# A change to a kernel

A Trainium2 kernel in raw Bass for eight cores. Each change is traced through the code before it is run; then its result is given, and at the end why.

## The inputs

From the reference program:

~~~python
kernel_name = 'mk_prb_d1_jaxref_2048_7d9f79'
def setup_inputs(seed: int = 0):
    np.random.seed(seed)
    _w = jnp.asarray
    def _L0_attn_setup():
        import jax, jax.numpy as jnp
        import numpy as np
        C = 8.0
        B, S, D = (4, 4096, 2048)
        key = jax.random.key(seed)
        k1, k2, k3, k4 = jax.random.split(key, 4)
        x = jax.random.normal(k1, (B, S, D), dtype=jnp.float32)
        std = 1.0 / np.sqrt(D)
        Wa = jax.random.normal(k2, (D, D), dtype=jnp.float32) * std
        Wx = jax.random.normal(k3, (D, D), dtype=jnp.float32) * std
        ba = jnp.zeros((D,), dtype=jnp.float32)
        bx = jnp.zeros((D,), dtype=jnp.float32)
        u = jax.random.uniform(k4, (D,), minval=0.9, maxval=0.999, dtype=jnp.float32)
        Lam = -jnp.log(u ** (-1.0 / C) - 1.0)
        return {'x': x, 'Wa': Wa, 'Wx': Wx, 'ba': ba, 'bx': bx, 'Lam': Lam}
    _L0_attn_in = _L0_attn_setup()
    def _L0_ffn_setup():
        import jax, jax.numpy as jnp
        import numpy as np
        RANK = 64
        SCALING = 1.0 / RANK
        TEMPERATURE = 1.0
        key = jax.random.key(seed)
        k_x, k_a, k_b, k_w = jax.random.split(key, 4)
        B_, S, D = (4, 2048, 2048)
        E, R, O = (8, RANK, 2048)
        x = jax.random.normal(k_x, (B_, S, D), dtype=jnp.float32)
        A = jax.random.normal(k_a, (E, R, D), dtype=jnp.float32) * (1.0 / np.sqrt(D))
        Bw = jax.random.normal(k_b, (E, O, R), dtype=jnp.float32) * 0.02
        Wr = jax.random.normal(k_w, (E, D), dtype=jnp.float32) * (1.0 / np.sqrt(D))
        br = jnp.zeros((E,), dtype=jnp.float32)
        return {'x': x, 'A': A, 'B': Bw, 'Wr': Wr, 'br': br}
    _L0_ffn_in = _L0_ffn_setup()
    _d = {
        "L0_attn_x": _L0_attn_in["x"],
        "L0_attn_Wa": _L0_attn_in["Wa"],
        "L0_attn_Wx": _L0_attn_in["Wx"],
        "L0_attn_ba": _L0_attn_in["ba"],
        "L0_attn_bx": _L0_attn_in["bx"],
        "L0_attn_Lam": _L0_attn_in["Lam"],
        "L0_ffn_A": _L0_ffn_in["A"],
        "L0_ffn_B": _L0_ffn_in["B"],
        "L0_ffn_Wr": _L0_ffn_in["Wr"],
        "L0_ffn_br": _L0_ffn_in["br"],
    }
    _x0 = _d["L0_attn_x"]
    _d["L0_attn_x"] = jax.random.normal(jax.random.fold_in(jax.random.key(seed), 1), (8, 2048, 2048), dtype=_x0.dtype)
    del _x0
    return _d
~~~

## The kernel

This version passes the check below. Parts that the changes do not touch are left out, as marked.

~~~python
import numpy as np
from contextlib import ExitStack
import concourse.bass as bass
import concourse.mybir as mybir
from concourse.bass_utils import run_bass_kernel_spmd
F32 = mybir.dt.float32
BF16 = mybir.dt.bfloat16
F16 = mybir.dt.float16
AF = mybir.ActivationFunctionType
ALU = mybir.AluOpType
AX = mybir.AxisListType.X
S = 2048
D = 2048
EPS = 1e-5
XS = 128.0
class Sem:
    def __init__(self, handle, name, marks, known):
        self.h = handle
        self.n = 0
        self.known = known
        self.at = marks.setdefault(name, {})
    def up(self, *key, by=1):
        self.n += by
        self.at[key] = self.n
        return self.h
    def __getitem__(self, key):
        key = key if isinstance(key, tuple) else (key,)
        return self, self.at[key] if self.known else self.at.get(key, 0)
class Eng:
    def __init__(self, e):
        self.e = e
        self.met = {}
    def wait_ge(self, *marks):
        for sem, v in marks:
            if self.met.get(id(sem), 0) < v:
                self.met[id(sem)] = v
                self.e.wait_ge(sem.h, v)
UNITS = 16
NR = 4
LA = 3
EU = (-2, -1)
XCOMBO = {"P1": 0, "P6": 1, "P7": 2, "P4": 3, "P2": 4, "P5": 5, "P3": 6}
SOURCE = {"P1": "A11", "P2": "A12", "P6": "S2", "P5": "S1", "P7": "S3",
          "P3": "S4", "P4": "A22"}
XD, WB, YB0 = 16, 6, 7
MADE = {"T1": (5, (("B12", 1), (0, -1))), "T3": (2, ((6, 1), ("B12", -1))),
        "T2": (1, ((2, 1), (0, 1))), "X3": (3, ((4, 1), (1, -1)))}
def items():
    out = [(0, u, n) for n in ("P1", "P2") for u in EU]
    for c in range(2):
        out += [(c, u, n) for n in ("P6", "P5", "P7", "P3", "P4") for u in EU]
        out += [(c, 0, "P1"), (c, 0, "P2")]
        for u in range(UNITS):
            y, last = u % 2 == 1, u == UNITS - 1
            out.append((c, u, "P6"))
            out += [(c, u, "H0")] if y else []
            out.append((c, u, "P5"))
            out += [(c, u, "H1")] if y else []
            out.append((c, u, "P7"))
            out += [(c, u, "H2")] if y else []
            out += [] if last else [(c, u + 1, "P1")]
            out += [(c, u, "H3")] if y else []
            out.append((c, u, "P3"))
            out += [(1, -2, "P1")] if last and c == 0 else []
            out.append((c, u, "P4"))
            if not last:
                out.append((c, u + 1, "P2"))
            elif c == 0:
                out += [(1, -2, "P2"), (1, -1, "P1"), (1, -1, "P2")]
    return out
ITEMS = items()
NP = len(ITEMS)
AT = {it: q for q, it in enumerate(ITEMS)}
# ... lines 74 to 92 left out
ROLE = roles()
GATED = [(0, 0), (0, 1), (1, 0), (1, 1), (0, 2), (0, 3), (1, 2), (1, 3)]
SPLITS = ((0, (0, 4)), (3, (6,)), (0, (5, 3)), (2, (2, 1)))
def extras():
    before, after = {}, {}
    def put(where, q, *step):
        where.setdefault(q, []).append(step)
    for c in range(2):
        put(before, AT[c, -1, "P7"], "router", c, 0)
        put(before, AT[c, -1, "P3"], "gates", c, 0)
        put(before, AT[c, -2, "P4"], "router", c, 1)
        q = AT[c, 0, "P1"]
        put(before, q, "gates", c, 1)
        for n in range(8):
            put(after, q + n - 1, "rows", c, n)
            put(before, q + n, "gated", c, n)
        for hp in range(8):
            put(after, AT[c, 2 * hp, "P6"], "bt load", c, hp)
    q = AT[0, 1, "P1"]
    for n in range(32):
        put(before, q + n * 6 // 7, "later load", n)
        put(after, q + n * 6 // 7 + 1, "later sum", n)
    put(after, q + 28, "roots")
    for hh, q in ((0, q + 29), (1, q + 79)):
        put(after, q, "diagonals", hh)
        put(before, q + 1, "spread", hh, 0)
        put(before, q + 2, "spread", hh, 1)
        put(before, q + 3, "land", 8 * hh)
        for kt in range(8):
            r, s = q + 5 + 6 * kt, 8 * hh + kt
            for k in range(4):
                put(after, r + k, "build", s, k)
            put(before, r + 2, "keep", s, 0)
            put(before, r + 2, "keep", s, 1)
            put(before, r + 4, "keep", s, 2)
            put(before, r + 4, "keep", s, 3)
            if kt < 7:
                put(before, r + 4, "land", s + 1)
    last = UNITS - 1
    for name, parts in (("P1", ((0, 0),)), ("P2", ((4, 0),)), ("P6", ((1, 0), (1, 1))),
                        ("P5", ((5, 0),)), ("H1", ((0, 1), (5, 1))), ("P7", ((2, 0), (2, 1))),
                        ("H2", ((4, 1),)), ("P3", ((6, 0), (6, 1))), ("P4", ((3, 0), (3, 1)))):
        for j, h in parts:
            put(after, AT[0, last, name] + 1, "reload", j, h)
    return before, after
def plan():
    steps = []
    add = steps.append
    before, after = extras()
    def item(q, combine=True, prep=True):
        if combine:
            add(("combine", q + LA + 1))
        steps.extend(before.get(q, ()))
        add(("product", q))
        if prep:
            add(("prep", q + LA))
        steps.extend(after.get(q, ()))
        add(("post", q))
    add(("constants",))
    for tb in range(2):
        for n in range(XD):
            add(("x load", tb, n))
    for name in ("A11", "A12"):
        for u in EU:
            add(("load", 0, u, name))
    for u in EU:
        for name in ("A21", "A22"):
            add(("load", 0, u, name))
    add(("mean", 0))
    for n in range(XD):
        add(("centre", 0, n))
    add(("scale", 0))
    add(("mean", 1))
    for kt in range(8):
        add(("norm", 0, kt))
    for n in range(XD):
        add(("centre", 1, n))
    add(("prep", 0))
    for kt in range(8, 16):
        add(("norm", 0, kt))
    add(("prep", 1))
    add(("scale", 1))
    add(("norm", 1, 0))
    add(("norm", 1, 8))
    item(0, False, False)
    add(("prep", 2))
    item(1, False, False)
    for kt in range(9):
        if kt < 7:
            add(("norm", 1, kt + 1))
            add(("norm", 1, kt + 9))
        for name, k in (("T1", kt), ("T2", kt - 1), ("T3", kt), ("X3", kt - 1)):
            if 0 <= k < 8:
                add(("made", name, k))
        if kt == 2:
            add(("prep", 3))
        if kt == 4:
            add(("combine", 4))
        if kt == 6:
            add(("combine", 5))
            add(("prep", 4))
    item(2, False)
    for q in range(3, NP):
        item(q)
    return steps
def program(marks, known):
    nc = bass.Bass("TRN2", target_bir_lowering=False)
    def din(name, shape, dt=F32):
        return nc.dram_tensor(name, shape, dt, kind="ExternalInput").ap()
    xin = din("x", [S, D])
    xT = din("xT", [D, S])
    wu = din("wu", [18, 4, 128, 1024])
# ... lines 205 to 213 left out
    out = nc.dram_tensor("out", [D, S], F32, kind="ExternalOutput").ap()
    hgd = nc.dram_tensor("hgd", [2, 4, 128, 2048], BF16, kind="Internal").ap()
    xd = nc.dram_tensor("xd", [7, 128, 8, 2, 512], F16, kind="Internal").ap()
    top = ExitStack()
    def sem(name):
        return Sem(top.enter_context(nc.semaphore(name)), name, marks, known)
    def sb(name, shape, dt=F32):
        return top.enter_context(nc.sbuf_tensor(name, shape, dt))
    ident = sb("identf", [128, 128])
    ones = sb("onesf", [128, 128])
# ... lines 224 to 249 left out
    ring = [sb(f"ring{j}", [128, 2048], BF16) for j in range(NR)]
# ... lines 251 to 255 left out
    bank = [top.enter_context(nc.psum_tensor(f"pb{j}", [128, 512], F32))
            for j in range(8)]
    cst_in = sem("cst_in")
# ... lines 259 to 261 left out
    x_in = [[sem(f"x_in{tb}_{n}") for n in range(16)] for tb in range(2)]
# ... lines 263 to 271 left out
    pe_stat, pe_made, pe_spread, pe_gate, pe_prod, pe_y = (
        sem(n) for n in ("pe_stat", "pe_made", "pe_spread", "pe_gate", "pe_prod", "pe_y"))
    act_x, act_g, act_w, act_r = (sem(n) for n in ("act_x", "act_g", "act_w", "act_r"))
    pool_x, pool_g, pool_w = (sem(n) for n in ("pool_x", "pool_g", "pool_w"))
    dve_s, dve_x, dve_g, dve_w, dve_r = (
        sem(n) for n in ("dve_s", "dve_x", "dve_g", "dve_w", "dve_r"))
    steps = plan()
    def ks(kt):
        return slice(kt * 128, kt * 128 + 128)
    def tcols(c, tb):
        return slice(c * 1024 + tb * 512, c * 1024 + tb * 512 + 512)
    def half(t, j):
        return t[:, j * 512:j * 512 + 512]
    def xc(j, kt, lo=False):
        o = kt * 1024 + (512 if lo else 0)
        return xs[j][:, o:o + 512]
    def x32(j, kt):
        return xs[j][:, kt * 1024:kt * 1024 + 1024].bitcast(F32)
    def source(tb, n):
        return ch[n][:] if tb else x32(1 if n < 8 else 3, n % 8)
    wb = [w[:] for w in wf] + [aux[:], btb[:].bitcast(F32)]
    auxh = [half(aux, o) for o in range(2)]
    T = [half(pa, i) for i in range(5)]
    BMT = T[0]
    DIAG = [[pa[:, 512 + 512 * w + 128 * i:640 + 512 * w + 128 * i] for i in range(4)]
            for w in range(2)]
    LT = [pa[:, 512 + 256 * i:768 + 256 * i] for i in range(4)]
    PAIR = [pa[:, 1536 + 512 * i:2048 + 512 * i].bitcast(F16).rearrange(
        "p (s w n) -> p s w n", s=2, w=2) for i in range(2)]
    sign16 = T[4].bitcast(BF16)
    SIGN = {1: sign16[:, 256:384], -1: sign16[:, 384:512]}
    MB, VB, TMPB = (4, 6), (5, 7), (4, 6, 5)
    RB, GB = (4, 5), (6, 7)
    C_, SCB, YB = 3, 2, (4, 5, 6, 7)
    S1B, S2B, XSB = ch[0], ch[1], ch[13]
    AB, IB, SB = [ch[j] for j in (2, 3, 4, 5)], [ch[j] for j in (6, 6, 7, 8)], ch[9:13]
    HT = {(0, 0): T[0], (1, 0): T[1], (0, 1): T[2], (1, 1): T[3], (2, 1): ch[6][:],
          (3, 1): ch[7][:], (2, 0): ch[8][:], (3, 0): ch[9][:]}
    LG, GX = (ch[10], ch[11]), (ch[12], ch[13])
    SG = [ch[14][:].bitcast(BF16), ch[15][:].bitcast(BF16)]
    def rt(c, hp, blk):
        j = blk if c or hp == 7 else blk % 2
        return (ch[14][:], ch[15][:], T[3], T[4])[j], rt_in[j]
    def rt_before(c, hp, blk):
        if hp == 0 and c == 0:
            return gating_done(0)
        if hp == 0:
            return gating_done(1)
        if c == 0 and hp == 7 and blk >= 2:
            return kept(15)
        return (dve_r["out", c, hp - 1, blk if c else 2 + blk % 2],)
    def wr_view(o):
        return bass.AP(wrhl, o, [[512, 128], [32, 16], [1, 8]])
    wr_src = bass.AP(pa, 4 * 512, [[2816, 128], [8, 16], [1, 8]])
    def tiles(first, step, n=2):
        return bass.AP(pa, 512 + 256 * first, [[2816, 128], [256 * step, n], [1, 256]])
    all_tiles = bass.AP(pa, 512, [[2816, 128], [512, 2], [256, 2], [1, 256]])
    all_means = bass.AP(pa, 0, [[2816, 128], [256, 2], [0, 2], [1, 256]])
    all_scales = bass.AP(bank[SCB], 0, [[512, 128], [256, 2], [0, 2], [1, 256]])
    def split_source(m):
        first, slots = SPLITS[m]
        return tiles(first, 1, len(slots))
    def split_into(m, w):
        return PAIR[m % 2][:, 0:len(SPLITS[m][1]), w, :]
    def kept(s):
        return [pair_out[m % 2][n][s, m] for m in (2, 3) for n in range(2)]
    def g4(t):
        return bass.AP(t, 0, [[32, 128], [8, 4], [1, 8]])
    def g4b(t):
        return bass.AP(t, 0, [[4, 128], [1, 4], [0, 8]])
    def g4s(t, o):
        return bass.AP(t, o, [[32, 128], [8, 4]])
    def hilo(q):
        r = ring[q % NR]
        return r[:, 0:1024], r[:, 1024:2048]
    def split_of(c, j, kt):
        if c:
            return (slot_in[j][kt // 4][j],)
        return act_x["hi", j, kt], (pool_x if j in (0, 4, 6, "B12") else dve_x)["lo", j, kt]
    def weight_of(q):
        return act_w["hi", q], pool_w["lo", q]
    def used(q):
        return (pe_y if ITEMS[q][2][0] == "H" else pe_prod)[q]
    def gating_done(c):
        return (act_g["hi", c, 7], pool_g["lo", c, 7], hg_out[0][c, 6], hg_out[1][c, 7],
                pe_gate["rows", c, 7], dve_g["gated", c, 7])
    def before(c, hp):
        return (c, hp - 1) if hp else (c - 1, 7)
    def weight_source(c, u, name):
        src = SOURCE[name]
        if src[0] == "A":
            again = u < 0 and src == "A22"
            return (wb_in[ROLE[c, u][src]]["again" if again else src, c, u],)
        return (dve_w[src, c, u],)
    NAME = {j: name for name, j in XCOMBO.items()}
    def sync_program(sync):
        q = Eng(sync)
        def load(c, u, name, key=None):
            r = ROLE[c, u][name]
            blk = ("A11", "A12", "A21", "A22").index(name)
            sync.dma_start(wb[r], wu[u + 2, blk]).then_inc(
                wb_in[r].up(key or name, c, u, by=16), 16)
        def residual(c, hp, blk):
            t, t_in = rt(c, hp, blk)
            sync.dma_start(t, xT[ks(hp + 8 * (blk // 2)), tcols(c, blk % 2)]).then_inc(
                t_in.up(c, hp, blk, by=16), 16)
        def store(c, hp, blk):
            q.wait_ge(dve_r["out", c, hp, blk])
            sync.dma_start(out[ks(hp + 8 * (blk // 2)), tcols(c, blk % 2)],
                           SB[blk][:]).then_inc(y_out[blk].up(c, hp, by=16), 16)
        def prep(i):
            if i >= NP:
                return
            c, u, name = ITEMS[i]
            n, s, last = u + 1, i % NR, u == UNITS - 1
            if name[0] == "H":
                kb = int(name[1])
                q.wait_ge(used(i - NR), *[hg_out[m % 2][c, m] for m in range(8)
                                          if GATED[m][1] == kb])
                sync.dma_start(ring[s][:], hgd[c, kb]).then_inc(hg_in[s].up(i, by=16), 16)
            elif u < 0:
                if name == "P5":
                    q.wait_ge(*weight_of(i))
                    load(c, u, "A22", "again")
                elif name == "P7":
                    q.wait_ge(*weight_of(i))
                    load(c, 0, "A21" if n == 0 else "A12")
                elif name == "P3" and n < 0:
                    q.wait_ge(*weight_of(i))
                    load(c, 0, "A22")
                elif name == "P3":
                    q.wait_ge(*weight_of(AT[c, -1, "P6"]), dve_w["S4", c, -1])
                    load(c, 0, "A11")
            elif last and c == 1:
# ... lines 406 to 409 left out
            elif name == "P5":
                q.wait_ge(*weight_of(i))
                load(1, -2, "A12") if last else load(c, n, "A11")
            elif name == "P7":
                q.wait_ge(dve_w["S3", c, u], dve_w["S2", c, u], *weight_of(AT[c, u, "P1"]))
                load(1, -1, "A11") if last else load(c, n, "A12")
                q.wait_ge(*weight_of(i))
                load(1, -1, "A12") if last else load(c, n, "A21")
            elif name == "P3":
                q.wait_ge(dve_w["S4", c, u], *weight_of(AT[c, u, "P6"]))
                load(1, -2, "A21") if last else load(c, n, "A22")
                if last:
                    q.wait_ge(*weight_of(i))
                    load(1, -2, "A22")
            elif name == "P4" and last:
                q.wait_ge(*weight_of(i))
                load(1, -1, "A21")
        def post(i):
            c, u, name = ITEMS[i]
            hp, last = u // 2, u == UNITS - 1
# ... lines 430 to 523 left out
    def tensor_program(tensor):
# ... lines 525 to 541 left out
        def y(i):
# ... lines 543 to 546 left out
            for o in range(2):
# ... lines 548 to 550 left out
                for tb in range(2):
# ... lines 552 to 562 left out
                    if kb == 3:
                        mm.then_inc(pe_y.up("y", c, hp, blk), 1)
            if kb == 3:
                pe_y.at[i,] = pe_y.n
            else:
                mm.then_inc(pe_y.up(i), 1)
        def bank_before(c, u, name):
            if name == "P6":
# ... lines 571 to 587 left out
            return dve_r["add", c, u - 1, "P3"] if name == "P2" else dve_r["add", c, u, "P2"]
        def product(i):
            c, u, name = ITEMS[i]
            if name[0] == "H":
# ... lines 592 to 599 left out
            j = XCOMBO[name]
            q.wait_ge(*weight_of(i))
            free = bank_before(c, u, name)
            if free:
                q.wait_ge(free)
            for kt in range(8):
                q.wait_ge(*split_of(c, j, kt))
                for n, (w, lo_x) in enumerate(((hi, False), (hi, True), (lo, False))):
                    mm = tensor.matmul(bank[b][:], w[:, ks(kt)], xc(j, kt, lo_x),
                                       start=(start and kt == 0 and n == 0),
                                       stop=(stop and kt == 7 and n == 2),
                                       skip_group_check=True)
            mm.then_inc(pe_prod.up(i), 1)
        made, earlier_made = 0, {}
        for step in steps:
            k, a = step[0], step[1:]
            if k == "mean":
                tb = a[0]
                q.wait_ge(cst_in["ones"])
                for n in range(XD):
                    q.wait_ge(x_in[tb][n]["x"])
                    mm = tensor.matmul(bank[MB[tb]][:], ones[:], source(tb, n), start=(n == 0),
                                       stop=(n == XD - 1), skip_group_check=True)
                mm.then_inc(pe_stat.up("mean", tb), 1)
            elif k == "centre":
                tb, n = a
                q.wait_ge(act_x["square", tb, n])
                tensor.matmul(bank[VB[tb]][:], ones[:], T[n % 4], start=(n == 0),
                              stop=(n == XD - 1), skip_group_check=True).then_inc(
                    pe_stat.up("square", tb, n), 1)
            elif k == "made":
                name, kt = a
                b = TMPB[made % 3]
                if made < 3:
                    q.wait_ge((dve_x["centred", 0, 15], dve_x["centred", 1, 15],
                               dve_x["norm", 0, 15])[made], dve_x["signs"])
                else:
                    q.wait_ge(*earlier_made[made % 3])
                j, terms = MADE[name]
                for n, (src, sign) in enumerate(terms):
                    q.wait_ge(*split_of(0, src, kt))
                    s = 1 if src == "B12" else src
                    for lo in (False, True):
                        mm = tensor.matmul(bank[b][:], SIGN[sign], xc(s, kt, lo),
                                           start=(n == 0 and not lo),
                                           stop=(n == len(terms) - 1 and lo),
                                           skip_group_check=True)
                mm.then_inc(pe_made.up(name, kt), 1)
                earlier_made[made % 3] = split_of(0, j, kt)
                made += 1
            elif k == "spread":
                hh, w = a
                q.wait_ge(dve_x["diagonals", hh], cst_in["ones"])
                if w:
                    q.wait_ge(act_x["spread", hh])
                else:
                    q.wait_ge(dve_x["n", 7] if hh else dve_r["add", 0, -2, "P3"])
                for i in range(4):
                    mm = tensor.matmul(bank[SCB][:, ks(i)], ones[:], DIAG[w][i],
                                       start=True, stop=True, skip_group_check=True)
                mm.then_inc(pe_spread.up(hh, w), 1)
            elif k == "router":
                router(*a)
            elif k == "gates":
# ... lines 664 to 667 left out
                for j in range(4):
                    mm = tensor.matmul(bank[GB[tb]][:, j * 8:j * 8 + 8], LG[tb][:, ks(j)],
                                       selr[:], start=True, stop=True, skip_group_check=True)
                mm.then_inc(pe_gate.up("logits", c, tb), 1)
            elif k == "gated":
                c, n = a
                q.wait_ge(dve_g["rows", c, n])
                q.wait_ge(dve_g["gated", c, n - 2] if n > 1 else dve_g["lt", c, n])
                for j in range(4):
                    mm = tensor.matmul(bank[GB[n % 2]][:, ks(j)], GX[n % 2][:, ks(j)], ident[:],
                                       start=True, stop=True, skip_group_check=True)
                mm.then_inc(pe_gate.up("rows", c, n), 1)
            elif k == "product":
                product(*a)
    def scalar_program(scalar):
        q = Eng(scalar)
        def split(j, kt, src):
            scalar.activation(xc(1 if j == "B12" else j, kt), src, AF.Copy).then_inc(
                act_x.up("hi", j, kt), 1)
        def sig(c, u, blk, src, bias, ht):
            dst = (IB if u % 2 else AB)[blk]
            scalar.activation(dst[:], src, AF.Sigmoid, bias=bias[:, ht:ht + 1],
                              scale=1.0 / XS).then_inc(act_r.up("sig", c, u, blk), 1)
        def copy(i):
            c, u, name = ITEMS[i]
            q.wait_ge(pe_prod[i])
            if u < 0:
# ... lines 695 to 702 left out
                elif name == "P4":
                    q.wait_ge(*split_of(0, 3, 7))
            else:
                dst, v, last = {"P1": (S1B, u - 1, "P7"), "P6": (S2B, u - 1, "P3"),
# ... lines 707 to 710 left out
                elif c:
                    q.wait_ge(dve_r["add", 0, 15, last])
            scalar.activation(dst, bank[u % 2][:], AF.Copy).then_inc(
                act_r.up("copy", c, u, name), 1)
        def post(i):
            c, u, name = ITEMS[i]
            if name in ("P1", "P6", "P7") or (u < 0 and name == "P4"):
# ... lines 718 to 749 left out
            if not isx and name in ("P5", "P3"):
# ... lines 751 to 754 left out
                else:
                    q.wait_ge(*weight_of(AT[c, -1, "P4"]))
                scalar.activation(btb[:, o * 1024:o * 1024 + 512], auxh[o], AF.Copy).then_inc(
                    act_w.up("bt", c, hp, o), 1)
            if name == "P4":
# ... lines 760 to 771 left out
        def pair(s, m):
            q.wait_ge(dve_x[("n", s) if m < 2 else ("X3", s)])
            if m > 1:
                q.wait_ge(*[pair_out[m % 2][n][s, m - 2] for n in range(len(SPLITS[m - 2][1]))])
            elif s:
                q.wait_ge(*[pair_out[m][n][s - 1, m + 2] for n in range(2)])
            scalar.activation(split_into(m, 0), split_source(m), AF.Copy).then_inc(
                act_x.up("pair", s, m), 1)
        made = 0
        for step in steps:
            k, a = step[0], step[1:]
            if k == "constants":
# ... lines 784 to 789 left out
                q.wait_ge(act_x["e"])
                scalar.activation(lam[:], cng[:], AF.Ln, bias=1.0).then_inc(act_x.up("ln"), 1)
                q.wait_ge(act_x["ln"])
                scalar.activation(cng[:], lam[:], AF.Copy, scale=-8.0).then_inc(
                    act_x.up("decay"), 1)
                q.wait_ge(wr_in["wr"], dve_x["router zero"])
                scalar.activation(wr_view(0), wr_src, AF.Copy).then_inc(act_x.up("router"), 1)
            elif k == "centre":
                tb, n = a
                q.wait_ge(dve_x["centred", tb, n])
                if n >= 4:
                    q.wait_ge(pe_stat["square", tb, n - 4])
                elif tb:
                    q.wait_ge(pe_stat["square", 0, 12 + n])
                scalar.activation(T[n % 4], source(tb, n), AF.Square).then_inc(
                    act_x.up("square", tb, n), 1)
            elif k == "scale":
                tb = a[0]
                q.wait_ge(pe_stat["square", tb, XD - 1], dve_x["eps"])
                scalar.activation(bank[VB[tb]][:], bank[VB[tb]][:], AF.Sqrt,
                                  bias=epsb[:, 1:2], scale=1.0 / XS ** 2).then_inc(
                    act_x.up("root", tb), 1)
            elif k == "norm":
                tb, n = a
                q.wait_ge(dve_x["norm", tb, n])
                kt = n % 8
                if tb == 1 and n < 8:
                    q.wait_ge(*split_of(0, 0, kt))
                split((0 if n < 8 else 4) if tb == 0 else ("B12" if n < 8 else 6), kt,
                      source(tb, n))
            elif k == "made":
                name, kt = a
                j = MADE[name][0]
                q.wait_ge(pe_made[name, kt])
                if name == "X3":
                    q.wait_ge(*split_of(0, 4, kt))
                split(j, kt, bank[TMPB[made % 3]][:])
                made += 1
            elif k == "roots":
# ... lines 829 to 833 left out
            elif k == "spread":
                hh, w = a
                if w == 0:
                    q.wait_ge(pe_spread[hh, 0])
                    if hh:
                        q.wait_ge(dve_x["n", 7])
                    scalar.activation(BMT, bank[SCB][:], AF.Copy).then_inc(
                        act_x.up("spread", hh), 1)
            elif k == "build":
# ... lines 843 to 849 left out
            elif k == "router":
# ... lines 851 to 854 left out
                else:
                    q.wait_ge(*split_of(0, 3, 7))
                scalar.activation(LG[tb][:], bank[RB[tb]][:], AF.Copy).then_inc(
                    act_g.up("logits", c, tb), 1)
            elif k == "gates":
# ... lines 860 to 890 left out
    def vector_program(vector):
        q = Eng(vector)
        def add(i):
            c, u, name = ITEMS[i]
            if u < 0:
                e = u + 2
                t = {"P2": T[e], "P7": ch[6 + e][:], "P3": T[2 + e]}[name]
                q.wait_ge(pe_prod[AT[c, u, "P5"] if name == "P7" else i],
                          act_r["copy", c, u, {"P2": "P1", "P7": "P7", "P3": "P6"}[name]])
                vector.tensor_tensor(t, t, bank[2 + e][:], ALU.add).then_inc(
                    dve_r.up("add", c, u, name), 1)
                return
            isx = u % 2
            s, b, blk = {"P2": (S1B, C_, 0), "P7": (S1B, C_, 3), "P3": (S2B, C_, 1)}[name]
            dst = (IB if isx else AB)[blk]
            hp = u // 2
            q.wait_ge(pe_prod[AT[c, u, "P5"] if name == "P7" else i],
                      act_r["copy", c, u, {"P2": "P1", "P7": "P7", "P3": "P6"}[name]])
            if isx and hp == 0:
                q.wait_ge(*gating_done(c))
            if isx and name == "P3":
                q.wait_ge(dve_r["scan", c, hp, 0])
            elif hp > 0 or c:
                q.wait_ge(dve_r["scan", *before(c, hp), 1 if isx and name == "P2" else blk])
            vector.tensor_tensor(dst[:], s[:], bank[b][:], ALU.add).then_inc(
                dve_r.up("add", c, u, name), 1)
# ... lines 917 to 961 left out
        def finish(c, hp, blk):
            sf = SB[blk]
            t, t_in = rt(c, hp, blk)
            q.wait_ge(pe_y["y", c, hp, blk], dve_r["scan", c, hp, blk | 1])
            if blk % 2 and c == 0:
                q.wait_ge(dve_r["carry", hp + 8 * (blk // 2)])
            vector.tensor_tensor(sf[:], sf[:], bank[YB[blk]][:], ALU.add).then_inc(
                dve_r.up("y", c, hp, blk), 1)
            q.wait_ge(dve_r["y", c, hp, blk], t_in[c, hp, blk])
            vector.tensor_tensor(sf[:], sf[:], t, ALU.add).then_inc(
                dve_r.up("out", c, hp, blk), 1)
        def post(i):
            c, u, name = ITEMS[i]
            hp, isx = u // 2, u % 2
# ... lines 976 to 1008 left out
        def combine(i):
            if i >= NP:
                return
            c, u, name = ITEMS[i]
            r = ROLE[c, u]
            a11, a12, a21, a22, s1, s2 = (
                wb[r[n]] for n in ("A11", "A12", "A21", "A22", "S1", "S2"))
            def s3():
                q.wait_ge(dve_w["S1", c, u], wb_in[r["A11"]]["A11", c, u])
                vector.tensor_tensor(a21, a11, a21, ALU.subtract).then_inc(
                    dve_w.up("S3", c, u), 1)
            if name == "P6":
                q.wait_ge(wb_in[r["A21"]]["A21", c, u], wb_in[r["A22"]]["A22", c, u])
                if u > 0:
                    q.wait_ge(*weight_of(AT[c, u - 1, "P3"]))
                elif u == 0:
                    q.wait_ge(*weight_of(AT[c, -1, "P3"]))
                vector.tensor_tensor(s1, a21, a22, ALU.add).then_inc(
                    dve_w.up("S1", c, u), 1)
                if u < 0:
                    s3()
                    q.wait_ge(dve_w["S3", c, u], *weight_of(AT[c, u, "P1"]))
                elif u > 0:
                    q.wait_ge(*weight_of(AT[c, u - 1, "P4"]))
                else:
                    q.wait_ge(*weight_of(AT[c, -2, "P4"]))
                q.wait_ge(dve_w["S1", c, u], wb_in[r["A11"]]["A11", c, u])
                vector.tensor_tensor(s2, s1, a11, ALU.subtract).then_inc(
                    dve_w.up("S2", c, u), 1)
            elif name == "P7" and u >= 0:
                s3()
            elif name == "P3":
                q.wait_ge(dve_w["S2", c, u], *weight_of(AT[c, u, "P2"]))
                vector.tensor_tensor(a12, a12, s2, ALU.subtract).then_inc(
                    dve_w.up("S4", c, u), 1)
        def build(s, kk):
            if kk == 0:
                hh = s // 8
                q.wait_ge(land_in[0]["land", s], land_in[1]["land", s], act_x["spread", hh])
                vector.tensor_tensor(all_tiles, all_tiles, all_means, ALU.subtract).then_inc(
                    dve_x.up("c", s), 1)
                q.wait_ge(dve_x["c", s], pe_spread[hh, 1])
                vector.tensor_tensor(all_tiles, all_tiles, all_scales, ALU.mult).then_inc(
                    dve_x.up("n", s), 1)
            elif kk == 2:
                q.wait_ge(dve_x["n", s], act_x["pair", s, 0], pool_x["pair", s, 0])
                vector.tensor_tensor(tiles(0, 2), tiles(2, 1), tiles(0, 2), ALU.subtract
                                     ).then_inc(dve_x.up("T1 T3", s), 1)
                q.wait_ge(dve_x["T1 T3", s], act_x["pair", s, 1], pool_x["pair", s, 1])
                vector.tensor_tensor(LT[3], LT[3], LT[0], ALU.subtract).then_inc(
                    dve_x.up("T2", s), 1)
                q.wait_ge(dve_x["T2", s])
                vector.tensor_tensor(LT[1], LT[1], LT[3], ALU.subtract).then_inc(
                    dve_x.up("X3", s), 1)
        def stats(tile, piece, src, *key):
            if piece == 0 and tile:
                q.wait_ge(dve_s["aggr", tile - 1])
            vector.bn_stats(st6[:, 6 * piece:6 * piece + 6], src).then_inc(dve_s.up(*key), 1)
            if piece == 3:
                q.wait_ge(dve_s[key])
                vector.bn_aggr(mv[:, 2 * tile:2 * tile + 2], st6[:]).then_inc(
                    dve_s.up("aggr", tile), 1)
        made = 0
        for step in steps:
            k, a = step[0], step[1:]
            if k == "constants":
# ... lines 1075 to 1077 left out
                q.wait_ge(id_in["ident"])
                vector.tensor_copy(SIGN[1], ident[:]).then_inc(dve_x.up("sign"), 1)
                vector.tensor_scalar(SIGN[-1], ident[:], -1.0, None, ALU.mult).then_inc(
                    dve_x.up("signs"), 1)
                q.wait_ge(wr_in["wr"], act_x["router"])
                vector.tensor_tensor(wr_view(8), wr_src, wr_view(0), ALU.subtract).then_inc(
                    dve_x.up("router"), 1)
            elif k == "centre":
                tb, n = a
                q.wait_ge(pe_stat["mean", tb])
                v = source(tb, n)
                vector.tensor_tensor(v, v, bank[MB[tb]][:], ALU.subtract).then_inc(
                    dve_x.up("centred", tb, n), 1)
            elif k == "scale":
                tb = a[0]
                q.wait_ge(act_x["root", tb])
                vector.reciprocal(bank[VB[tb]][:], bank[VB[tb]][:]).then_inc(
                    dve_x.up("scale", tb), 1)
            elif k == "norm":
                tb, n = a
                q.wait_ge(dve_x["scale", tb], act_x["square", tb, n])
                v = source(tb, n)
                vector.tensor_tensor(v, v, bank[VB[tb]][:], ALU.mult).then_inc(
                    dve_x.up("norm", tb, n), 1)
            elif k == "made":
                name, kt = a
                j = MADE[name][0]
                q.wait_ge(pe_made[name, kt], act_x["hi", j, kt])
                if name == "X3":
                    q.wait_ge(*split_of(0, 4, kt))
                vector.tensor_tensor(xc(j, kt, True), bank[TMPB[made % 3]][:], xc(j, kt),
                                     ALU.subtract).then_inc(dve_x.up("lo", j, kt), 1)
                made += 1
            elif k == "later sum":
# ... lines 1112 to 1114 left out
            elif k == "diagonals":
                hh = a[0]
                if hh:
                    q.wait_ge(*[done["pair", 7, m] for m in (2, 3) for done in (act_x, pool_x)])
                else:
                    q.wait_ge(act_x["sd", 1])
# ... lines 1121 to 1135 left out
            elif k == "rows":
# ... lines 1137 to 1144 left out
                else:
                    q.wait_ge(*split_of(0, 3, 7))
                vector.tensor_copy(GX[n % 2].rearrange("p (j e r) -> p j e r", j=4, e=2), gv
                                   ).then_inc(dve_g.up("rows", c, n), 1)
            elif k == "gated":
                c, n = a
                tb, kb = GATED[n]
                u, name = ((-2, "P2"), (-1, "P2"), (-2, "P3"), (-1, "P3"), (-2, "P4"), (-1, "P4"),
                           (-2, "P7"), (-1, "P7"))[n]
                q.wait_ge(act_r["copy", c, u, "P4"] if name == "P4" else dve_r["add", c, u, name])
                q.wait_ge(pe_gate["rows", c, n])
                vector.tensor_tensor(HT[kb, tb], HT[kb, tb], bank[GB[n % 2]][:], ALU.mult
# ... lines 1157 to 1161 left out
    def gates(vector, q, c, tb):
# ... lines 1163 to 1168 left out
        q.wait_ge(dve_g["mx", c, tb])
        vector.tensor_tensor(g4(g_ls), g4(g_lt), g4b(g_mx), ALU.subtract).then_inc(
            dve_g.up("ls", c, tb), 1)
        q.wait_ge(act_g["exp", c, tb])
# ... lines 1173 to 1195 left out
        q.wait_ge(dve_g["c", c, tb])
        vector.scalar_tensor_tensor(g_g[tb][:], g_pr[:], 1.0 / (64.0 * XS), g_c1[:], ALU.mult,
                                    ALU.mult).then_inc(dve_g.up("gates", c, tb), 1)
    def pool_program(pool):
        q = Eng(pool)
        def less(dst, src, hi, mark, *key_of):
            pool.tensor_tensor(dst, src, hi, ALU.subtract).then_inc(mark.up(*key_of), 1)
        for step in steps:
            k, a = step[0], step[1:]
            if k == "norm":
                tb, n = a
                kt = n % 8
                j = (0 if n < 8 else 4) if tb == 0 else ("B12" if n < 8 else 6)
                s = 1 if j == "B12" else j
                q.wait_ge(dve_x["norm", tb, n], act_x["hi", j, kt])
                less(xc(s, kt, True), source(tb, n), xc(s, kt), pool_x, "lo", j, kt)
            elif k == "build":
                s, kk = a
                for m in {1: (0, 1), 3: (2, 3)}.get(kk, ()):
                    q.wait_ge(act_x["pair", s, m])
                    less(split_into(m, 1), split_source(m), split_into(m, 0), pool_x,
                         "pair", s, m)
            elif k == "gated":
                c, n = a
                tb, kb = GATED[n]
                sg = SG[n % 2]
                q.wait_ge(act_g["hi", c, n])
                if n >= 2:
                    q.wait_ge(hg_out[n % 2][c, n - 2])
                less(half(sg, 1), HT[kb, tb], half(sg, 0), pool_g, "lo", c, n)
            elif k == "prep":
# ... lines 1227 to 1230 left out
                hi, lo = hilo(i)
                q.wait_ge(*weight_source(c, u, name), act_w["hi", i])
                if i >= NR:
                    q.wait_ge(used(i - NR))
# ... lines 1235 to 1244 left out
    with nc.Block("all") as blk:
        @blk.sync
        def _(sync):
            sync_program(sync)
        @blk.tensor
        def _(tensor):
            tensor_program(tensor)
        @blk.scalar
        def _(scalar):
            scalar_program(scalar)
        @blk.vector
        def _(vector):
            vector_program(vector)
        @blk.gpsimd
        def _(gpsimd):
            pool_program(gpsimd)
    top.close()
    return nc
def build_nc():
    marks = {}
    program(marks, False)
    return program(marks, True)
def _prep_shared(inputs):
# ... lines 1268 to 1270 left out
    A = np.asarray(inputs["L0_ffn_A"], f32)
    B = np.asarray(inputs["L0_ffn_B"], f32)
# ... lines 1273 to 1277 left out
    def tiles(W):
        v = W.reshape(2, -1, 128, 2, 8, 128)
        return v.transpose(1, 0, 3, 5, 4, 2).reshape(-1, 4, 128, 1024)
# ... lines 1281 to 1287 left out
    return {
# ... lines 1289 to 1295 left out
        "brb": np.ascontiguousarray(np.tile(br.reshape(1, 8), (128, 4))),
# ... lines 1297 to 1300 left out
def kernel(**inputs):
    x = np.asarray(inputs["L0_attn_x"], np.float32)
    shared = _prep_shared(inputs)
    nc = build_nc()
    in_maps = [dict(shared, x=np.ascontiguousarray(x[c]),
                    xT=np.ascontiguousarray(x[c].T)) for c in range(8)]
    res = run_bass_kernel_spmd(nc, in_maps, core_ids=list(range(8)))
    outp = np.empty((8, S, D), np.float32)
    for c, r in enumerate(res.results):
        outp[c] = np.asarray(r["out"]).T
    return outp
~~~

## The check

Each version is built for the chip and then run in the instruction-level simulator with its race detector on. The run must end, and the outputs must be finite and agree with the reference within bounds. A version can fail by a data race, a semaphore race, a deadlock, NaN or inf, wrong values, a read of memory that it has not written, or a refusal by the build. The simulator fills memory that was never written with NaN and refuses most reads of bytes that still belong to an earlier tile.

## Change 1, to the kernel above

~~~diff
--- before.py
+++ after.py
@@ -43,12 +43,12 @@
 SOURCE = {"P1": "A11", "P2": "A12", "P6": "S2", "P5": "S1", "P7": "S3",
           "P3": "S4", "P4": "A22"}
 XD, WB, YB0 = 16, 6, 7
-MADE = {"T1": (5, (("B12", 1), (0, -1))), "T3": (2, ((6, 1), ("B12", -1))),
-        "T2": (1, ((2, 1), (0, 1))), "X3": (3, ((4, 1), (1, -1)))}
+EORD = (("P5", "P6", "P7", "P3", "P4"), ("P6", "P5", "P7", "P3", "P4"))
+MADE = {"T3": (2, 1, 0), "X3": (3, 4, 1)}
 def items():
     out = [(0, u, n) for n in ("P1", "P2") for u in EU]
     for c in range(2):
-        out += [(c, u, n) for n in ("P6", "P5", "P7", "P3", "P4") for u in EU]
+        out += [(c, u, n) for n in EORD[c] for u in EU]
         out += [(c, 0, "P1"), (c, 0, "P2")]
         for u in range(UNITS):
             y, last = u % 2 == 1, u == UNITS - 1
@@ -139,13 +139,11 @@
     steps = []
     add = steps.append
     before, after = extras()
-    def item(q, combine=True, prep=True):
-        if combine:
-            add(("combine", q + LA + 1))
+    def item(q):
+        add(("combine", q + LA + 1))
         steps.extend(before.get(q, ()))
         add(("product", q))
-        if prep:
-            add(("prep", q + LA))
+        add(("prep", q + LA))
         steps.extend(after.get(q, ()))
         add(("post", q))
     add(("constants",))
@@ -158,41 +156,67 @@
     for u in EU:
         for name in ("A21", "A22"):
             add(("load", 0, u, name))
-    add(("mean", 0))
+    for n in range(XD):
+        add(("mean", 0, n))
+    add(("mean out", 0))
     for n in range(XD):
         add(("centre", 0, n))
+        add(("mean", 1, n))
+    add(("mean out", 1))
     add(("scale", 0))
-    add(("mean", 1))
+    add(("prep", 0))
     for kt in range(8):
         add(("norm", 0, kt))
+        add(("split", 0, kt))
     for n in range(XD):
         add(("centre", 1, n))
-    add(("prep", 0))
-    for kt in range(8, 16):
-        add(("norm", 0, kt))
+    add(("product", 0))
     add(("prep", 1))
+    add(("product", 1))
+    for kt in range(8):
+        add(("norm", 0, kt + 8))
+        add(("split", 4, kt))
     add(("scale", 1))
-    add(("norm", 1, 0))
-    add(("norm", 1, 8))
-    item(0, False, False)
     add(("prep", 2))
-    item(1, False, False)
-    for kt in range(9):
-        if kt < 7:
-            add(("norm", 1, kt + 1))
-            add(("norm", 1, kt + 9))
-        for name, k in (("T1", kt), ("T2", kt - 1), ("T3", kt), ("X3", kt - 1)):
-            if 0 <= k < 8:
-                add(("made", name, k))
-        if kt == 2:
+    add(("product", 2))
+    for kt in range(8):
+        add(("norm", 1, kt))
+        add(("T1", kt))
+        add(("split", 5, kt))
+        if kt == 3:
+            add(("combine", 4))
             add(("prep", 3))
-        if kt == 4:
-            add(("combine", 4))
-        if kt == 6:
+            add(("post", 0))
+        if kt == 5:
             add(("combine", 5))
             add(("prep", 4))
-    item(2, False)
-    for q in range(3, NP):
+            add(("post", 1))
+    add(("product", 3))
+    add(("post", 2))
+    add(("product", 4))
+    for kt in range(8):
+        add(("norm", 1, kt + 8))
+        add(("T2", kt))
+        add(("split", 1, kt))
+        if kt == 2:
+            add(("prep", 5))
+            add(("post", 3))
+        if kt == 4:
+            add(("combine", 6))
+            add(("prep", 6))
+    add(("product", 5))
+    add(("post", 4))
+    add(("combine", 7))
+    for kt in range(8):
+        add(("made", "T3", kt))
+        add(("made", "X3", kt))
+        add(("split", 6, kt))
+        if kt == 1:
+            add(("prep", 7))
+        if kt == 4:
+            add(("prep", 8))
+    add(("post", 5))
+    for q in range(6, NP):
         item(q)
     return steps
 def program(marks, known):
@@ -301,6 +325,7 @@
     sign16 = T[4].bitcast(BF16)
     SIGN = {1: sign16[:, 256:384], -1: sign16[:, 384:512]}
     MB, VB, TMPB = (4, 6), (5, 7), (4, 6, 5)
+    MEAN = [half(ring[3][:].bitcast(F32), tb) for tb in range(2)]
     RB, GB = (4, 5), (6, 7)
     C_, SCB, YB = 3, 2, (4, 5, 6, 7)
     S1B, S2B, XSB = ch[0], ch[1], ch[13]
@@ -347,7 +372,14 @@
     def split_of(c, j, kt):
         if c:
             return (slot_in[j][kt // 4][j],)
-        return act_x["hi", j, kt], (pool_x if j in (0, 4, 6, "B12") else dve_x)["lo", j, kt]
+        return act_x["hi", j, kt], (dve_x if j in (2, 3) else pool_x)["lo", j, kt]
+    def centred(tb, n):
+        return (pool_x if n % 3 == 2 else dve_x)["centred", tb, n]
+    def split_tile(j, kt):
+        return {0: (source(0, kt), dve_x["norm", 0, kt]),
+                4: (source(0, kt + 8), dve_x["norm", 0, kt + 8]),
+                6: (source(1, kt + 8), dve_x["norm", 1, kt + 8]),
+                5: (source(1, kt), dve_x["first T1", kt]), 1: (source(1, kt), dve_x["first T2", kt])}[j]
     def weight_of(q):
         return act_w["hi", q], pool_w["lo", q]
     def used(q):
@@ -391,7 +423,7 @@
                 sync.dma_start(ring[s][:], hgd[c, kb]).then_inc(hg_in[s].up(i, by=16), 16)
             elif u < 0:
                 if name == "P5":
-                    q.wait_ge(*weight_of(i))
+                    q.wait_ge(*weight_of(i), dve_w["S2", c, u])
                     load(c, u, "A22", "again")
                 elif name == "P7":
                     q.wait_ge(*weight_of(i))
@@ -614,13 +646,12 @@
         for step in steps:
             k, a = step[0], step[1:]
             if k == "mean":
-                tb = a[0]
-                q.wait_ge(cst_in["ones"])
-                for n in range(XD):
-                    q.wait_ge(x_in[tb][n]["x"])
-                    mm = tensor.matmul(bank[MB[tb]][:], ones[:], source(tb, n), start=(n == 0),
-                                       stop=(n == XD - 1), skip_group_check=True)
-                mm.then_inc(pe_stat.up("mean", tb), 1)
+                tb, n = a
+                q.wait_ge(cst_in["ones"], x_in[tb][n]["x"])
+                mm = tensor.matmul(bank[MB[tb]][:], ones[:], source(tb, n), start=(n == 0),
+                                   stop=(n == XD - 1), skip_group_check=True)
+                if n == XD - 1:
+                    mm.then_inc(pe_stat.up("mean", tb), 1)
             elif k == "centre":
                 tb, n = a
                 q.wait_ge(act_x["square", tb, n])
@@ -631,19 +662,16 @@
                 name, kt = a
                 b = TMPB[made % 3]
                 if made < 3:
-                    q.wait_ge((dve_x["centred", 0, 15], dve_x["centred", 1, 15],
-                               dve_x["norm", 0, 15])[made], dve_x["signs"])
+                    q.wait_ge(dve_x["norm", 1, 15], dve_x["signs"])
                 else:
                     q.wait_ge(*earlier_made[made % 3])
-                j, terms = MADE[name]
-                for n, (src, sign) in enumerate(terms):
+                j, plus, minus = MADE[name]
+                for src, sign in ((plus, 1), (minus, -1)):
                     q.wait_ge(*split_of(0, src, kt))
-                    s = 1 if src == "B12" else src
                     for lo in (False, True):
-                        mm = tensor.matmul(bank[b][:], SIGN[sign], xc(s, kt, lo),
-                                           start=(n == 0 and not lo),
-                                           stop=(n == len(terms) - 1 and lo),
-                                           skip_group_check=True)
+                        mm = tensor.matmul(bank[b][:], SIGN[sign], xc(src, kt, lo),
+                                           start=(sign == 1 and not lo),
+                                           stop=(sign == -1 and lo), skip_group_check=True)
                 mm.then_inc(pe_made.up(name, kt), 1)
                 earlier_made[made % 3] = split_of(0, j, kt)
                 made += 1
@@ -682,7 +710,7 @@
     def scalar_program(scalar):
         q = Eng(scalar)
         def split(j, kt, src):
-            scalar.activation(xc(1 if j == "B12" else j, kt), src, AF.Copy).then_inc(
+            scalar.activation(xc(j, kt), src, AF.Copy).then_inc(
                 act_x.up("hi", j, kt), 1)
         def sig(c, u, blk, src, bias, ht):
             dst = (IB if u % 2 else AB)[blk]
@@ -796,7 +824,7 @@
                 scalar.activation(wr_view(0), wr_src, AF.Copy).then_inc(act_x.up("router"), 1)
             elif k == "centre":
                 tb, n = a
-                q.wait_ge(dve_x["centred", tb, n])
+                q.wait_ge(centred(tb, n))
                 if n >= 4:
                     q.wait_ge(pe_stat["square", tb, n - 4])
                 elif tb:
@@ -809,14 +837,18 @@
                 scalar.activation(bank[VB[tb]][:], bank[VB[tb]][:], AF.Sqrt,
                                   bias=epsb[:, 1:2], scale=1.0 / XS ** 2).then_inc(
                     act_x.up("root", tb), 1)
-            elif k == "norm":
-                tb, n = a
-                q.wait_ge(dve_x["norm", tb, n])
-                kt = n % 8
-                if tb == 1 and n < 8:
+            elif k == "mean out":
+                tb = a[0]
+                q.wait_ge(pe_stat["mean", tb])
+                scalar.activation(MEAN[tb], bank[MB[tb]][:], AF.Copy).then_inc(
+                    act_x.up("mean", tb), 1)
+            elif k == "split":
+                j, kt = a
+                src, mark = split_tile(j, kt)
+                q.wait_ge(mark)
+                if j == 1:
                     q.wait_ge(*split_of(0, 0, kt))
-                split((0 if n < 8 else 4) if tb == 0 else ("B12" if n < 8 else 6), kt,
-                      source(tb, n))
+                split(j, kt, src)
             elif k == "made":
                 name, kt = a
                 j = MADE[name][0]
@@ -1017,7 +1049,7 @@
                 q.wait_ge(dve_w["S1", c, u], wb_in[r["A11"]]["A11", c, u])
                 vector.tensor_tensor(a21, a11, a21, ALU.subtract).then_inc(
                     dve_w.up("S3", c, u), 1)
-            if name == "P6":
+            if name == (EORD[c][0] if u < 0 else "P6"):
                 q.wait_ge(wb_in[r["A21"]]["A21", c, u], wb_in[r["A22"]]["A22", c, u])
                 if u > 0:
                     q.wait_ge(*weight_of(AT[c, u - 1, "P3"]))
@@ -1025,6 +1057,7 @@
                     q.wait_ge(*weight_of(AT[c, -1, "P3"]))
                 vector.tensor_tensor(s1, a21, a22, ALU.add).then_inc(
                     dve_w.up("S1", c, u), 1)
+            if name == "P6":
                 if u < 0:
                     s3()
                     q.wait_ge(dve_w["S3", c, u], *weight_of(AT[c, u, "P1"]))
@@ -1084,10 +1117,11 @@
                     dve_x.up("router"), 1)
             elif k == "centre":
                 tb, n = a
-                q.wait_ge(pe_stat["mean", tb])
-                v = source(tb, n)
-                vector.tensor_tensor(v, v, bank[MB[tb]][:], ALU.subtract).then_inc(
-                    dve_x.up("centred", tb, n), 1)
+                if n % 3 != 2:
+                    q.wait_ge(act_x["mean", tb])
+                    v = source(tb, n)
+                    vector.tensor_tensor(v, v, bank[MB[tb]][:], ALU.subtract).then_inc(
+                        dve_x.up("centred", tb, n), 1)
             elif k == "scale":
                 tb = a[0]
                 q.wait_ge(act_x["root", tb])
@@ -1099,6 +1133,16 @@
                 v = source(tb, n)
                 vector.tensor_tensor(v, v, bank[VB[tb]][:], ALU.mult).then_inc(
                     dve_x.up("norm", tb, n), 1)
+            elif k == "T1":
+                kt = a[0]
+                q.wait_ge(dve_x["norm", 1, kt], dve_x["norm", 0, kt])
+                vector.tensor_tensor(source(1, kt), source(1, kt), source(0, kt), ALU.subtract
+                                     ).then_inc(dve_x.up("first T1", kt), 1)
+            elif k == "T2":
+                kt = a[0]
+                q.wait_ge(dve_x["norm", 1, kt + 8], *split_of(0, 5, kt))
+                vector.tensor_tensor(source(1, kt), source(1, kt + 8), source(1, kt), ALU.subtract
+                                     ).then_inc(dve_x.up("first T2", kt), 1)
             elif k == "made":
                 name, kt = a
                 j = MADE[name][0]
@@ -1202,13 +1246,18 @@
             pool.tensor_tensor(dst, src, hi, ALU.subtract).then_inc(mark.up(*key_of), 1)
         for step in steps:
             k, a = step[0], step[1:]
-            if k == "norm":
-                tb, n = a
-                kt = n % 8
-                j = (0 if n < 8 else 4) if tb == 0 else ("B12" if n < 8 else 6)
-                s = 1 if j == "B12" else j
-                q.wait_ge(dve_x["norm", tb, n], act_x["hi", j, kt])
-                less(xc(s, kt, True), source(tb, n), xc(s, kt), pool_x, "lo", j, kt)
+            if k == "mean out":
+                tb = a[0]
+                q.wait_ge(act_x["mean", tb])
+                for n in range(2, XD, 3):
+                    v = source(tb, n)
+                    less(v, v, MEAN[tb], pool_x, "centred", tb, n)
+            elif k == "split":
+                j, kt = a
+                q.wait_ge(act_x["hi", j, kt])
+                if j == 1:
+                    q.wait_ge(*split_of(0, 0, kt))
+                less(xc(j, kt, True), split_tile(j, kt)[0], xc(j, kt), pool_x, "lo", j, kt)
             elif k == "build":
                 s, kk = a
                 for m in {1: (0, 1), 3: (2, 3)}.get(kk, ()):
~~~

### Trace

1. The diff, in order.
   - `EORD` puts P5 before P6 for c=0, u<0. `MADE` keeps only T3 and X3. `items` follows `EORD`.
   - `plan` splits "mean" into single matmuls, adds "mean out", "split", "T1" and "T2", and writes items 0 to 5 out by hand.
   - `MEAN` overlays `ring[3]` as two F32 halves.
   - `split_of` takes the low mark from Vector for j 2 and 3 only. `centred` and `split_tile` are new.
   - The sync P5 branch also waits on `dve_w["S2", c, u]`.
   - Tensor: per-n mean and two-term made. Scalar: mean out and split.
   - Vector: `combine` is divided, centring skips n%3==2, and T1 and T2 are new. Pool: a third of the centring, and all splits except 2 and 3.

2. Algebra. Old: T1 = B12 - X0, T3 = X6 - B12, T2 = T3 + X0, X3 = X4 - T2. New: T1 = `source(1,kt) - source(0,kt)`; T2 = `source(1,kt+8)` - T1 = X6 - B12 + X0; T3 = slot 1 - slot 0 = X6 - B12; X3 = slot 4 - slot 1. The four agree.

3. Plan coverage. New items: 0,1 P1; 2,3 P2; 4,5 P5; 6,7 P6; 8,9 P7; 10,11 P3; 12,13 P4. Products 0 to 5, posts 0 to 5 and preps 0 to 8 each appear once; `item(6)` adds prep 9 and combine 10. Combines 4 to 7 appear; 8 and 9 are P7 with u<0, where `combine` does nothing. The smallest `extras` key is item 9 (the router), so nothing is dropped by skipping `item` for q<6.

4. Does `MEAN` in `ring[3]` collide with prep 3? `MEAN[0]` is bytes 0 to 2047, the hi half; `MEAN[1]` is the lo half. Scalar writes hi 3 after its `q.wait_ge(centred(tb, n))` for all 32 tiles, covering both Vector and Pool. Pool writes lo 3 only after `act_w["hi", i]`, hence after the same waits. Closed. GpSimd reads only the SBUF copy, which the Trainium skill's PSUM page requires, since that engine cannot touch PSUM.

5. Centring. Tile n=2: Pool waits `act_x["mean", 0]`, which follows `pe_stat["mean", 0]`, so the matmul has read the raw tile. Tile 15 (15%3=0) belongs to Vector. Norm waits `act_x["square", tb, n]`, which followed `centred`, so Pool's write reaches Vector. Vector reads bank 4 or 6 only after Scalar's copy of it completed. The interleaved means of tb=1 use bank 6 and the squares of tb=0 bank 5, so no open group shares a bank. T scratch for (1,0) waits `pe_stat["square", 0, 12]`.

6. Cycle in the prologue? Scalar runs mean out 1, scale 0, prep 0, splits 0, then centre 1; Vector runs scale 0, norms 0 to 7, then centre 1; Tensor runs the tb=0 squares, the tb=1 squares, then product 0. Each wait points to an earlier step. Vector's post 2 needs product 2 and the P1 copy of Scalar's post 0, placed at kt=3; product 2 needs only prep 2 and split 4. Product 4 waits on that add, before which Vector has finished T1 for all kt. There is no cycle.

7. In-place tiles. T1 at kt 0 overwrites `ch[0]` after norm (1,0). Scalar split 5 waits "first T1"; Pool follows `act_x["hi", 5, 0]`. T2 waits `split_of(0, 5, kt)`, so both readers are done; kt=7 reads `ch[15]` after norm (1,15). Split 1 writes `xs[1]`, the home of `source(0,kt)`: Scalar and Pool wait `split_of(0, 0, kt)`, and "first T2" follows T1, the last other reader. X3 writes `xs[3]` after `split_of(0, 4, kt)` on Scalar and Vector. Every key in the `split_tile` dictionary is produced for kt 0 to 7.

8. Weights. Combine 4 makes S1; combine 6 makes S3 and S2 once `weight_of` of item 0 is met. With P5 first, could A22's second load destroy S1 before S2 reads it? The added `dve_w["S2", c, u]` closes that. Sync then stalls until combine 6, whose A11, A21 and A22 loads were issued at the start, so no cycle arises. For c=1 P6 is still first and runs both parts. Slot roles are left out.

9. Does P5 before P6 break PSUM? P6 concerns bank u%2 and P5 bank 2+e, as `copy` and `add` show; P5 waits `dve_r["add", c, u, "P2"]`, the mark that the printed return names too. The rest of `bank_before` is left out.

10. Made now has 16 trips. The first three wait `dve_x["norm", 1, 15]`, after which banks 4, 6 and 5 have no reader left on Vector; Scalar's reads were waited for by then too. Trip 3 reuses bank 4 after trip 0's Scalar and Vector marks.

11. Readers of `ch[8..15]` moved: split 6 now follows X3, so `split_of(0, 3, 7)` no longer implies Pool's lo 6. Can LG (`ch[10]`, `ch[11]`) be overwritten early? Router 0 stands before item 9, after product 8, which waits `pool_w["lo", 8]`. Prep 8 stands after split 6 kt=4 on Pool's queue, past kt=2 and 3, and its completion on all cores follows theirs. Closed. P4's copy into `ch[8]`, `ch[9]` comes after the P3 products, which wait for all of split 6. GX comes after the P3 adds. P7's copy into `ch[6+e]` comes after T3, hence after split 1.

12. Bank tail. Trip 15 (X3, kt 7) uses `TMPB[0]` = bank 4; before the change the last trip ended in bank 6. Router 0 writes `RB[0]` = bank 4 after product 8. `split_of(0, 2, 7)` covers Vector up to T3 kt 7 only, one step short of the X3 low part. The wait that would cover it is inside `router`, which is left out. The visible Scalar branch of the router waits `split_of(0, 3, 7)`, but that does not order Tensor's write. No printed line shows a failure here, yet this is the least certain place. Banks 6 and 5 are reused after product 10 or 11 and after Vector's later adds.

13. Weighing. No fault is established by the printed code. The riskiest new access visible is the reuse of `ring[3]` for `MEAN`, closed by `q.wait_ge(centred(tb, n))`; after that the A22 reload, closed by the S2 wait. The remaining doubt is a possible bank 4 race between Vector's X3 read and the router, resting on unseen lines. The forecast is that the change passes.

Verdict before the run: it passes the check (chance of passing: 72 in 100).

### Result

The version passed the check. It also gave the right result on a Trainium2 chip.

## Why change 1 passed

A near version failed with a data race:

~~~text
PsumBankConflict: PSUM bank conflict (core 0): DVE READ(pb4) and the earlier Activation READ(pb4) both use PSUM bank 4, partitions 0-31, and nothing orders them: the earlier instruction is Activation instruction #12 and engine DVE is only synchronized with Activation instructions through #11.
Prior Instruction I-9430 : ACT Activation out=[dt.float32@ring3_set:[[1024, 128], [1, 512]]] in=[dt.float32@pb4_set:[[512, 128], [1, 512]], 0, 1, 0] func=ActivationFunctionType.Copy  update:S[act_x]++1
[cut]
~~~

From that version to this one:

~~~diff
--- before.py
+++ after.py
@@ -380,5 +380,5 @@
                 4: (source(0, kt + 8), dve_x["norm", 0, kt + 8]),
                 6: (source(1, kt + 8), dve_x["norm", 1, kt + 8]),
-                5: (source(1, kt), dve_x["T1", kt]), 1: (source(1, kt), dve_x["T2", kt])}[j]
+                5: (source(1, kt), dve_x["first T1", kt]), 1: (source(1, kt), dve_x["first T2", kt])}[j]
     def weight_of(q):
         return act_w["hi", q], pool_w["lo", q]
@@ -1119,5 +1119,5 @@
                 tb, n = a
                 if n % 3 != 2:
-                    q.wait_ge(pe_stat["mean", tb])
+                    q.wait_ge(act_x["mean", tb])
                     v = source(tb, n)
                     vector.tensor_tensor(v, v, bank[MB[tb]][:], ALU.subtract).then_inc(
@@ -1138,10 +1138,10 @@
                 q.wait_ge(dve_x["norm", 1, kt], dve_x["norm", 0, kt])
                 vector.tensor_tensor(source(1, kt), source(1, kt), source(0, kt), ALU.subtract
-                                     ).then_inc(dve_x.up("T1", kt), 1)
+                                     ).then_inc(dve_x.up("first T1", kt), 1)
             elif k == "T2":
                 kt = a[0]
                 q.wait_ge(dve_x["norm", 1, kt + 8], *split_of(0, 5, kt))
                 vector.tensor_tensor(source(1, kt), source(1, kt + 8), source(1, kt), ALU.subtract
-                                     ).then_inc(dve_x.up("T2", kt), 1)
+                                     ).then_inc(dve_x.up("first T2", kt), 1)
             elif k == "made":
                 name, kt = a
~~~

The riskiest place is mean centring. Two engines read each mean bank: Scalar copies `bank[MB[tb]]` into `MEAN[tb]` for Pool, which cannot read PSUM, and Vector subtracts the same bank directly. `q.wait_ge(act_x["mean", tb])` puts Vector after the copy completes.

The near version waited on `pe_stat["mean", tb]`, which orders Vector only after the matmul. Both engines could then read bank 4 at once. The message names the Activation copy from `pb4_set` to `ring3_set`, which is `MEAN[0]`. The unnamed DVE read is likely the centring of tile 0.

The rule is in the message and in the Trainium skill's PSUM page: Scalar and Vector may not access one bank and quadrant together, reads included. Before change 1 Scalar had no mean copy, so Vector's wait on `pe_stat` sufficed.

Other new accesses close too. `MEAN` in `ring[3]` is not overwritten until every tile is centred; the A22 reload waits for `dve_w["S2", c, u]`. The mark "first T2" also stays distinct from the ("T2", s) that `build` increments later on `dve_x`. The near version still shared that key: Scalar, emitted before Vector, would take the later count from the first pass, and a deadlock would be likely. Its message reports only the bank conflict, so that second fault is read from the code.

The trace in hindsight. The forecast was right. Step 5 decided it: "Vector reads bank 4 or 6 only after Scalar's copy of it completed."

Step 8 is false in "makes S3 and S2 once `weight_of` of item 0 is met": `s3()` precedes that wait, so only S2 follows it. Step 7 checked that "Every key" is produced, never whether "first T2" is distinct from the keys of `build`. Step 6's "Each wait points to an earlier step" holds for the three queues it lists, not for Sync: its wait for S2 in prep 4 points to combine 6, which the plan places later, and only step 8 shows that this closes no cycle.

Step 9 used the printed end of `bank_before`, with its earlier branches left out. Step 12's counts hold: trip 15 uses bank 4, the old trip 31 bank 6. Its doubt rested on the left-out router wait; the pass shows no conflict in the simulator, and the chip run gave the right result.

To carry over. When a change adds a second engine that reads a PSUM bank, check that one of the two readers is ordered after the other, not only after the matmul, because Scalar and Vector reads of one bank and quadrant collide.
